# A change to a kernel

A Trainium2 kernel in raw Bass. Each change is traced through the code before it is run; then its result is given, and at the end why.

## The inputs

From the reference program:

~~~python
kernel_name = 'mk_flamingo_gated_d2_seqx_r4_a9d166'
~~~

The reference program's inputs, by name, type and shape:

~~~text
x: float32 [2, 512, 512]
ctx_2048: float32 [2, 1024, 512]
mask_BxS2_bk0: bool [2, 1024]
mask_1xSxS2_ff0: float32 [1, 512, 1024]
g_xattn: float32 [2]
g_ffn: float32 [2]
L0_ffn_w_gate_up: float32 [2816, 512]
L0_ffn_w_down: float32 [512, 1408]
L1_xattn_Wq: float32 [512, 2048]
L1_xattn_bq: float32 [2048]
L1_xattn_Wk: float32 [512, 512]
L1_xattn_bk: float32 [512]
L1_xattn_Wv: float32 [512, 512]
L1_xattn_bv: float32 [512]
L1_xattn_Wo: float32 [2048, 512]
L1_xattn_qn_w: float32 [128]
L1_xattn_kn_w: float32 [128]
L1_ffn_w_gate_up: float32 [4096, 512]
L1_ffn_w_down: float32 [512, 2048]
~~~

## The kernel

This version passes the check below. Parts that the changes do not touch are left out, as marked.

~~~python
from contextlib import ExitStack
from collections import namedtuple
import concourse.bass as bass
from concourse import mybir
P = 128
B, S, D, M = 2, 512, 512, 1024
KD = D // P
TB = S // P
NT = B * TB
MC = M // P
I0 = 1408
IC0 = I0 // P
NH, NKV, HD = 16, 4, 128
# ... lines 14 to 30 left out
AX = mybir.AxisListType.X
# ... lines 32 to 73 left out
def aggregate(dve, g, stat):
    for t in range(NT):
        dve.wait_ge(*stat.at(t + 1))
        dve.bn_aggr(g.mv[:, t, :], g.stats[:, t, :]).then_inc(stat.sem, 1)
def deviations(pool, g, stat, rstds):
    pool.wait_ge(*stat.at(2 * NT))
    pool.tensor_scalar(g.rstd[:, :], g.mv[:, :, 1], LN_EPS, 1.0, ALU.add, ALU.mult).then_inc(rstds.sem, 1)
    pool.wait_ge(*rstds.at(1))
    pool.tensor_tensor(g.rstd[:, :], g.rstd[:, :], g.neghalf[:, 0:NT], ALU.pow).then_inc(rstds.sem, 1)
# ... lines 83 to 111 left out
def weight_rows(a, i):
    gate_up = 2 * I0 // P
    if not isinstance(i, int) or i < NH:
        return a.qT[:, i, :]
    late = late_weights(a)
    return late.down[i - gate_up] if i >= gate_up else late.gate_up[:, i - NH, :]
def first_attention(nc, g, k, a, w):
# ... lines 119 to 121 left out
    with ExitStack() as ctx:
# ... lines 123 to 154 left out
        stat = sem("stat")
# ... lines 156 to 180 left out
        with nc.Block() as block:
# ... lines 182 to 202 left out
            def _(pool):
                constants(pool, g, made)
                for b in range(B):
                    t = slice(b * TB, (b + 1) * TB)
                    pool.wait_ge(stat, 2 * TB * (b + 1))
# ... lines 208 to 220 left out
            def _(act):
                act.wait_ge(gates_in, 32)
                act.activation(g.gates[:, :], gates_raw[:, :], ACT.Tanh).then_inc(tanhed, 1)
                def split_context(pieces):
                    for i in pieces:
                        src, dst = piece(i // NPIECE, i % NPIECE)
                        act.wait_ge(raw_in[i % RING], 16 * (i // RING + 1))
                        act.activation(dst[0], ring(i, dst[0]), ACT.Copy).then_inc(split_h, 1)
                split_context(range(KD))
                def copy_mask(t):
                    act.wait_ge(masks, 2 * B + 1)
                    act.activation(mask_add[:, :], mask_bias[:, t // TB, :], ACT.Copy).then_inc(mask_set, 1)
                def split_x(t):
                    act.wait_ge(x_turned, t + 1)
                    act.activation(xnT[0][:, :, :], psX[:, :, :], ACT.Copy).then_inc(xT_h, 1)
# ... lines 236 to 239 left out
                def split_p(t):
                    for j in range(2):
                        act.wait_ge(p_turned, 2 * t + j + 1)
                        act.activation(probsT[0][:, 4 * j:4 * j + 4, :].rearrange("p c q -> p (c q)"), psT[:, j, :],
                                       ACT.Copy).then_inc(pT_h, 1)
# ... lines 245 to 264 left out
                with act.Fori(2, NT - 2) as t:
# ... lines 266 to 269 left out
            def _(dve):
                def statistics(b):
                    for t in range(b * TB, (b + 1) * TB):
                        dve.wait_ge(x_in[b], 16 * TB)
                        dve.bn_stats(stats[:, t, :], g.x[:, t, :]).then_inc(stat, 1)
                    for t in range(b * TB, (b + 1) * TB):
                        dve.wait_ge(stat, t + b * TB + 1)
                        dve.bn_aggr(mv[:, t, :], stats[:, t, :]).then_inc(stat, 1)
# ... lines 278 to 301 left out
                def split_p(t):
                    for j in range(2):
                        dve.wait_ge(pT_h, 2 * t + j + 1)
                        c = slice(4 * j, 4 * j + 4)
# ... lines 306 to 310 left out
                for b in range(B):
                    dve.tensor_reduce(valid[:, b:b + 1], mask8[:, b, :], AX, ALU.max).then_inc(masks, 1)
# ... lines 313 to 326 left out
                def peaks(tiles):
                    for i in tiles:
                        if i % 4 == 0:
                            dve.wait_ge(w.lands[i // 4 if i < NH else 4], 16)
                        dve.tensor_reduce(w.peak[:, i:i + 1], weight_rows(a, i), AX, ALU.max, apply_absolute_value=True).then_inc(w.peaked, 1)
# ... lines 332 to 355 left out
                with dve.Fori(2, TB) as t:
# ... lines 357 to 362 left out
            def _(pe):
# ... lines 364 to 373 left out
                    for half in range(2):
                        for c in range(KD):
                            m = mm3(pe, psS[:, half * 512:(half + 1) * 512], [x[:, c, :] for x in xnT],
                                    [x[:, c, half * 512:(half + 1) * 512] for x in cT[b]], c == 0, c == KD - 1)
                    m.then_inc(scores, 1)
                def turn_p(t):
                    pe.wait_ge(p_normed, t + 1)
                    for j in range(2):
                        for c in range(4):
                            kc = 4 * j + c
                            m = pe.transpose(psT[:, j, c * P:(c + 1) * P], probs[:, kc * P:(kc + 1) * P], g.ident[:, :])
                        m.then_inc(p_turned, 1)
                def read(t, b):
                    if isinstance(t, int) and t == 0:
                        pe.wait_ge(split_l, NPIECE)
                    if b == 1:
                        pe.wait_ge(pool_done, POOL_LN + 2 * (NPIECE - KD))
                    for j in range(2):
                        pe.wait_ge(pT_h, 2 * t + j + 1)
                        pe.wait_ge(pT_l, 2 * t + j + 1)
                        if j == 0 and not (isinstance(t, int) and t == 0):
                            pe.wait_ge(added, t)
                        for c in range(4 * j, 4 * j + 4):
                            m = mm3(pe, psO[:, :], [x[:, c, :] for x in probsT], [x[:, c, :] for x in cN[b]], c == 0, c == MC - 1)
                    m.then_inc(read_out, 1)
                pe.wait_ge(made, 3)
                turn_x(0)
                keep_warm(pe, g, psO, 38)
                pe.wait_ge(split_l, KD)
                score(0, 0)
                turn_x(1)
                def step(t, b, b1, ahead2):
                    turn_p(t)
                    if b1 is not None:
                        score(t + 1, b1)
                    if ahead2:
                        turn_x(t + 2)
                    read(t, b)
                step(0, 0, 0, True)
                with pe.Fori(1, TB - 1) as t:
                    step(t, 0, 0, True)
                step(TB - 1, 0, 1, True)
                with pe.Fori(TB, NT - 2) as t:
                    step(t, 1, 1, True)
                step(NT - 2, 1, 1, False)
                step(NT - 1, 1, None, False)
def quantised_weights(nc, g, k, a, q, w):
    NB = 4
    NW = 2 * I0 // P
    ND = D // P
    with ExitStack() as ctx:
        sb, ps, sem = pools(nc, ctx)
        shifted = [sb(f"w_shifted{i}", [P, I0]) for i in range(NB)]
        whole = [sb(f"w_whole{i}", [P, I0], BF16) for i in range(NB)]
        psW = [ps(f"psW{i}", [P, 1024], BF16) for i in range(NB)]
        psV = [ps(f"psV{i}", [P, 1024], BF16) for i in range(2)]
        psB = [ps(f"psB{i}", [P, 4 * P]) for i in range(2)]
        scaled, inverted = sem("w_scaled"), sem("w_inverted")
        shift = sem("w_shift")
        rounded = sem("w_rounded")
        turned = sem("w_turned")
        spread = sem("w_spread")
        kept, down_kept = sem("w_kept"), sem("w_down_kept")
        spread_kept = sem("w_spread_kept")
        stat, rstds = norm_signals(g, 0)[:2]
        LAST = NW + ND
        groups = [range(i, min(i + 4, NW)) for i in range(0, NW, 4)] + [range(NW, LAST)]
        with nc.Block() as block:
            def width(i):
                return I0 if isinstance(i, int) and i >= NW else D
            def inverse_known(i):
                return 2 if isinstance(i, int) and i >= NW else 1
            @block.vector
            def _(dve):
                def scales(lo, hi, n):
                    dve.wait_ge(w.peaked, hi)
                    dve.tensor_scalar(w.scale[:, lo:hi], w.peak[:, lo:hi], 1.0 / QMAX, QEPS, ALU.mult, ALU.max).then_inc(scaled, 1)
                    dve.wait_ge(scaled, n)
                    dve.reciprocal(w.inverse[:, lo:hi], w.scale[:, lo:hi]).then_inc(inverted, 1)
                def keep(i, b):
# ... lines 454 to 459 stand in the diff
                    out, first = (q.wd_scale, NW) if tiles[0] >= NW else (q.wgu_scale, 0)
# ... lines 461 to 479 stand in the diff
                    act.wait_ge(inverted, inverse_known(i))
# ... lines 481 to 491 stand in the diff
                    for b in range(NB):
# ... lines 493 to 501 stand in the diff
                    wait_alone(pool, (shift, i + 1))
# ... lines 503 to 511 stand in the diff
                for n in range(NW // NB * NB, LAST):
                    whole_numbers(n, n % NB)
            @block.tensor
            def _(pe):
                def spread_scales(n):
                    tiles = groups[n]
                    if n >= 2:
                        pe.wait_ge(spread_kept, n - 1)
                    pe.wait_ge(scaled, inverse_known(tiles[0]))
                    for c, i in enumerate(tiles):
                        m = pe.matmul(psB[n % 2][:, c * P:(c + 1) * P], w.scale[:, i:i + 1].broadcast_to([P, P]), g.ident[:, :], start=True, stop=True)
                    m.then_inc(spread, 1)
                def turn(i, b):
                    down = isinstance(i, int) and i >= NW
# ... lines 526 to 532 stand in the diff
                        m = pe.transpose(dst, whole[b][:, c * P:(c + 1) * P], g.ident16[:, :])
                    m.then_inc(turned, 1)
                for n in range(NB):
                    turn(n, n)
                with pe.Fori(1, NW // NB) as j:
                    for b in range(NB):
                        turn(NB * j + b, b)
                for n in range(NW // NB * NB, NW):
                    turn(n, n % NB)
                for n in range(len(groups) - 1):
                    spread_scales(n)
                for n in range(NW, LAST):
                    turn(n, n % NB)
                spread_scales(len(groups) - 1)
def quantised_ffn(nc, g, k, a, q):
    W = [512, 512, I0 - 1024]
    AT = [0, 512, 1024]
    with ExitStack() as ctx:
        sb, ps, sem = pools(nc, ctx)
        xn = sb("q_xn", [P, D])
        x_shift = sb("q_x_shift", [P, D])
        x16 = sb("q_x16", [P, D], BF16)
        xT = [sb(f"q_xT{i}", [P, KD, P], BF16) for i in range(2)]
        px, sx, rx = (sb(f"q_{n}", [P, NT]) for n in ("px", "sx", "rx"))
        ph, sh, rh, hs, og = (sb(f"q_{n}", [P, NT]) for n in ("ph", "sh", "rh", "hs", "og"))
        gate = [sb(f"q_gate{i}", [P, 512]) for i in range(2)]
        gate_s = [sb(f"q_gate_silu{i}", [P, 512]) for i in range(2)]
        h = [sb(f"q_h{i}", [P, I0]) for i in range(2)]
        h_shift = [sb(f"q_h_shift{i}", [P, I0]) for i in range(2)]
        h16 = [sb(f"q_h16{i}", [P, I0], BF16) for i in range(2)]
        hT = sb("q_hT", [P, IC0, P], BF16)
        res = sb("q_res", [P, D])
        psG = [ps(f"psG{i}", [P, 512]) for i in range(2)]
        psU = [ps(f"psU{i}", [P, 512]) for i in range(2)]
        psX = ps("q_psX", [P, KD * P], BF16)
        psH = [ps(f"psH{i}", [P, 1024], BF16) for i in range(2)]
        psD = ps("psD", [P, D])
        _, rstds, normed, x_turned = norm_signals(g, 0)
        x_peaked, x_scaled, x_inverted = sem("q_x_peaked"), sem("q_x_scaled"), sem("q_x_inverted")
        x_shifted, x_rounded, x_kept = sem("q_x_shifted"), sem("q_x_rounded"), sem("q_x_kept")
        gates_done, ups_done = sem("q_gates_done"), sem("q_ups_done")
        gate_scaled, silued, weighted, multiplied = sem("q_gate_scaled"), sem("q_silued"), sem("q_weighted"), sem("q_multiplied")
        h_stats, h_ready = sem("q_h_stats"), sem("q_h_ready")
        h_shifted, h_rounded, h_turned, h_kept = sem("q_h_shifted"), sem("q_h_rounded"), sem("q_h_turned"), sem("q_h_kept")
        downed, rescaled, added = sem("q_downed"), sem("q_rescaled"), sem("q_added")
        first = lambda t, n: isinstance(t, int) and t < n
        def tiles(engine, step):
            def peeled(t):
                step(t, t % 2, t >= 2, t >= 1, t + 1 < NT, t + 2 < NT, t + 3 < NT)
            peeled(0)
            peeled(1)
            with engine.Fori(1, NT // 2 - 2) as j:
                step(2 * j, 0, True, True, True, True, True)
                step(2 * j + 1, 1, True, True, True, True, True)
            for t in range(NT - 4, NT):
                peeled(t)
        with nc.Block() as block:
            @block.sync
            def _(sp):
                load_context(sp, g, k, a, 0)
            @block.gpsimd
            def _(pool):
                def round_x(t):
                    wait_alone(pool, (x_shifted, t + 1))
                    if not first(t, 1):
                        wait_alone(pool, x_turned.at(t))
                    pool.tensor_scalar(x16[:, :], x_shift[:, :], -MAGIC, 1.0, ALU.add, ALU.mult).then_inc(x_rounded, 1)
                def weight(t, b, c):
                    s = (3 * b + c) % 2
                    wait_alone(pool, (silued, 3 * t + c + 1))
                    pool.tensor_tensor(gate_s[s][:, 0:W[c]], gate_s[s][:, 0:W[c]], q.wgu_scale[:, I0 + AT[c]:I0 + AT[c] + W[c]],
                                       ALU.mult).then_inc(weighted, 1)
                def round_h(t, b):
                    wait_alone(pool, (h_shifted, t + 1))
                    if not first(t, 2):
                        wait_alone(pool, (h_turned, t - 1))
                    pool.tensor_scalar(h16[b][:, :], h_shift[b][:, :], -MAGIC, 1.0, ALU.add, ALU.mult).then_inc(h_rounded, 1)
                def step(t, b, before2, before, after, after2, after3):
                    weight(t, b, 1)
                    weight(t, b, 2)
# ... lines 613 to 622 left out
            def _(dve):
                dve.wait_ge(*rstds.at(2))
                def norm_x(t):
# ... lines 626 to 629 left out
                    dve.tensor_reduce(col(px, t), xn[:, :], AX, ALU.max, apply_absolute_value=True).then_inc(x_peaked, 1)
# ... lines 631 to 646 left out
                def scales(t, b):
                    dve.wait_ge(multiplied, 3 * t + 3)
                    dve.tensor_reduce(col(ph, t), h[b][:, :], AX, ALU.max, apply_absolute_value=True).then_inc(h_stats, 1)
                    dve.wait_ge(h_stats, 4 * t + 1)
                    dve.tensor_scalar(col(ph, t), col(ph, t), col(sx, t), 1.0 / QMAX, ALU.mult, ALU.mult).then_inc(h_stats, 1)
                    dve.wait_ge(h_stats, 4 * t + 2)
                    dve.tensor_scalar(col(sh, t), col(ph, t), QEPS, None, ALU.max).then_inc(h_stats, 1)
                    dve.wait_ge(h_stats, 4 * t + 3)
                    dve.reciprocal(col(rh, t), col(sh, t)).then_inc(h_stats, 1)
                    dve.wait_ge(h_stats, 4 * t + 4)
                    dve.tensor_scalar(col(hs, t), col(rh, t), col(sx, t), None, ALU.mult).then_inc(h_ready, 1)
                    dve.tensor_scalar(col(og, t), col(sh, t), g.gates[:, 2:3], None, ALU.mult).then_inc(h_ready, 1)
# ... lines 659 to 666 left out
                def step(t, b, before2, before, after, after2, after3):
# ... lines 668 to 678 left out
                    scales(t, b)
# ... lines 680 to 686 left out
            def _(act):
                def shift_x(t):
# ... lines 689 to 691 left out
                    act.activation(x_shift[:, :], xn[:, :], ACT.Copy, bias=MAGIC, scale=col(rx, t)).then_inc(x_shifted, 1)
                def keep_x(t, b):
# ... lines 694 to 696 left out
                    act.activation(xT[b][:, :, :].rearrange("p c q -> p (c q)"), psX[:, :], ACT.Copy).then_inc(x_kept, 1)
# ... lines 698 to 703 left out
                def shift_h(t, b):
# ... lines 705 to 707 left out
                    act.activation(h_shift[b][:, :], h[b][:, :], ACT.Copy, bias=MAGIC, scale=col(hs, t)).then_inc(h_shifted, 1)
                def keep_h(t):
# ... lines 710 to 712 left out
                    act.activation(hT[:, 0:8, :].rearrange("p c q -> p (c q)"), psH[0][:, :], ACT.Copy).then_inc(h_kept, 1)
                    act.activation(hT[:, 8:IC0, :].rearrange("p c q -> p (c q)"), psH[1][:, 0:(IC0 - 8) * P], ACT.Copy).then_inc(h_kept, 1)
# ... lines 715 to 735 left out
            def _(pe):
# ... lines 737 to 753 left out
                def turn_h(t, b):
# ... lines 755 to 757 left out
                    for c in range(IC0):
                        m = pe.transpose(psH[c // 8][:, (c % 8) * P:(c % 8 + 1) * P], h16[b][:, c * P:(c + 1) * P], g.ident16[:, :])
                    m.then_inc(h_turned, 1)
                def down(t):
# ... lines 762 to 764 left out
                    for c in range(IC0):
                        m = pe.matmul(psD[:, :], hT[:, c, :], q.wdT[:, c, :], start=(c == 0), stop=(c == IC0 - 1))
# ... lines 767 to 792 left out
def load_gate_up(sp, g, k, a, c, r):
    for i in range(2):
        f = slice(i * I1 + c * P, i * I1 + (c + 1) * P) if isinstance(c, int) else ds(c * P + i * I1, P)
# ... lines 796 to 805 left out
def project(nc, g, k, a, m, b):
# ... lines 807 to 820 left out
    with ExitStack() as ctx:
# ... lines 822 to 841 left out
        NQ = len(qk)
        S_ = lambda name, per_batch: Signal(g, "c_" + name, per_batch, b)
# ... lines 844 to 849 left out
        stat, rstds, qw_made = S_("stat", 2 * TB), S_("rstds", 2), S_("qw_made", 1)
# ... lines 851 to 853 left out
        meaned, rooted, scaled, turned, kept_h = (S_(n, NQ) for n in ("meaned", "rooted", "scaled", "turned", "kept_h"))
# ... lines 855 to 861 left out
        def weight_piece(n):
            w, c = n // KD, n % KD
            rows_ = slice(c * P, (c + 1) * P)
# ... lines 865 to 867 left out
        with nc.Block() as block:
# ... lines 869 to 892 left out
            def _(pool):
                pool.wait_ge(*small_in.at(32))
                pool.tensor_scalar(qw[:, :], norm_w[:, 1:2], -(float(HD) ** -0.5), 1.0, ALU.mult, ALU.mult).then_inc(qw_made.sem, 1)
                pool.wait_ge(*stat.at(2 * TB))
                pool.tensor_scalar(rstd[:, :], mv[:, :, 1], LN_EPS, 1.0, ALU.add, ALU.mult).then_inc(rstds.sem, 1)
                pool.wait_ge(*rstds.at(1))
                pool.tensor_tensor(rstd[:, :], rstd[:, :], g.neghalf[:, 0:TB], ALU.pow).then_inc(rstds.sem, 1)
# ... lines 900 to 911 left out
            def _(act):
                def split_w(n):
# ... lines 914 to 920 left out
                    act.activation(w_hl[w % 2][0][:, c, :], landed(n), ACT.Copy).then_inc(w_h.sem, 1)
                def split_context(n):
                    act.wait_ge(*lands[n].at(32 if n < KD else 16))
                    act.activation(context(n)[0], a.v[:, n, :], ACT.Copy).then_inc(ctx_h.sem, 1)
# ... lines 925 to 927 left out
                def keep(u):
                    i = nth[u]
                    act.wait_ge(*turned.at(i + 1))
                    out = psT[i % 2][:, :].rearrange("p (h r) -> p h r", h=GROUP)
                    r = slice(row(u) * P, (row(u) + 1) * P)
                    if u == 0:
                        act.wait_ge(*w_l.at(KD))
                    if u < NK:
                        act.wait_ge(*small_in.at(32))
                        act.activation(a.kT[0][:, :, r], out, ACT.Copy, scale=norm_w[:, 0:1]).then_inc(kept_h.sem, 1)
                    else:
                        act.wait_ge(*qw_made.at(1))
                        h0 = (group(u) - 2) * GROUP
                        act.activation(a.qT[:, h0:h0 + GROUP, r], out, ACT.Copy, scale=qw[:, 0:1]).then_inc(kept_h.sem, 1)
                for u in range(UNITS + LAG):
# ... lines 943 to 947 left out
                    if u in nth:
# ... lines 949 to 954 left out
                        for j in range(GROUP):
                            c = slice(j * HD, (j + 1) * HD)
                            act.activation(squares[:, c], rows[:, u % 4, c], ACT.Square,
                                           accum_out=sums[:, i % 4, j:j + 1]).then_inc(squared.sem, 1)
                    if NK <= u < NK + TB:
                        t = u - NK
                        act.wait_ge(*x_turned.at(t + 1))
                        act.activation(xnT[0][:, :, t * P:(t + 1) * P], psX[:, :].rearrange("p (c q) -> p c q", c=KD), ACT.Copy).then_inc(x_h.sem, 1)
                    if u - LAG in nth:
                        keep(u - LAG)
            @block.vector
            def _(dve):
# ... lines 967 to 977 left out
                def norms():
                    for t in range(TB):
                        dve.bn_stats(stats[:, t, :], g.x[:, b * TB + t, :]).then_inc(stat.sem, 1)
                    for t in range(TB):
                        dve.wait_ge(*stat.at(t + 1))
                        dve.bn_aggr(mv[:, t, :], stats[:, t, :]).then_inc(stat.sem, 1)
                norms()
                def norm_x(t):
                    dve.wait_ge(*rstds.at(2))
# ... lines 987 to 989 left out
                for u in range(UNITS + LAG):
                    if u < UNITS:
# ... lines 992 to 996 left out
                        else:
                            out = rows[:, u % 4, :]
                            if nth[u] >= 4:
                                dve.wait_ge(*turned.at(nth[u] - 3))
# ... lines 1001 to 1016 left out
                    if 0 <= u - LAG - 1 < NK:
                        v = u - LAG - 1
                        dve.wait_ge(*kept_h.at(v + 1))
                        r = slice(v * P, (v + 1) * P)
# ... lines 1021 to 1030 left out
            def _(pe):
                def turn(u):
# ... lines 1033 to 1039 left out
                    mm.then_inc(turned.sem, 1)
                keep_warm(pe, g, psX, 40)
                for u in range(UNITS + LAG):
                    if u < UNITS:
# ... lines 1044 to 1053 left out
                        r = slice(row(u) * P, (row(u) + 1) * P)
# ... lines 1055 to 1071 left out
def attend(nc, g, k, a, m, b):
# ... lines 1073 to 1075 left out
    with ExitStack() as ctx:
# ... lines 1077 to 1090 left out
        S_ = lambda name, per_batch: Signal(g, "a_" + name, per_batch, b)
        wo_lands = out_landings(g, b)
        q_h, q_l, kept = S_("q_h", NH), S_("q_l", NH), S_("kept", NH)
# ... lines 1094 to 1106 left out
        def run(engine, prologue, step):
# ... lines 1108 to 1110 left out
            with engine.Fori(1, NKV - 1) as G:
# ... lines 1112 to 1117 left out
        with nc.Block() as block:
# ... lines 1119 to 1123 left out
            def _(pool):
# ... lines 1125 to 1131 left out
                def split_v(G, half):
                    c = slice(4 * half, 4 * half + 4)
# ... lines 1134 to 1166 left out
            def _(act):
# ... lines 1168 to 1175 left out
                def split_p(G, hh, c):
# ... lines 1177 to 1180 left out
                    act.activation(pT[c % 2][0][:, :], psT[c % 2][:, :], ACT.Copy).then_inc(pT_h.sem, 1)
# ... lines 1182 to 1185 left out
                def keep(G, hh):
                    act.wait_ge(*chunks.at(MC * (number(G, hh) + 1)))
                    act.activation(head_of(a.qT, G, hh), psO[hh % 2][:, :], ACT.Copy).then_inc(kept.sem, 1)
                def step(G, hh, last):
                    for t in range(QT):
                        split_p(G, hh, 2 * t)
                        split_p(G, hh, 2 * t + 1)
                        if t == 0 and not is_first(G, hh, 1):
                            keep(*((G, hh - 1) if hh else (G - 1, GROUP - 1)))
# ... lines 1195 to 1197 left out
                keep(NKV - 1, GROUP - 1)
            @block.vector
            def _(dve):
# ... lines 1201 to 1203 left out
                def split_v(G, half):
                    c = slice(4 * half, 4 * half + 4)
                    dve.wait_ge(*v_h.at(2 * G + half + 1))
                    hd = slice(G * HD, (G + 1) * HD) if isinstance(G, int) else ds(G * HD, HD)
# ... lines 1208 to 1258 left out
            def _(pe):
# ... lines 1260 to 1279 left out
                def read(G, hh, c):
# ... lines 1281 to 1284 left out
                    if c == 0:
                        if not is_first(G, hh, 2):
                            pe.wait_ge(*kept.at(number(G, hh) - 1))
# ... lines 1288 to 1304 left out
def project_out(nc, g, k, a, m, b):
    with ExitStack() as ctx:
# ... lines 1307 to 1312 left out
        S_ = lambda name, per_batch: Signal(g, "o_" + name, per_batch, b)
# ... lines 1314 to 1317 left out
        with nc.Block() as block:
# ... lines 1319 to 1329 left out
            def _(act):
                def split(h, s, r, turn):
# ... lines 1332 to 1334 left out
                    act.activation(w_hl[r][0][:, :], raw[:, s, :], ACT.Copy).then_inc(w_h.sem, 1)
                    act.activation(o_hl[r][0][:, :], a.qT[:, h, :], ACT.Copy).then_inc(o_h.sem, 1)
                for h in range(RAW):
                    split(h, h, h % 2, 0)
                with act.Fori(1, NH // RAW) as j:
# ... lines 1340 to 1342 left out
            def _(dve):
# ... lines 1344 to 1348 left out
                with dve.Fori(0, NH // RAW) as j:
# ... lines 1350 to 1358 left out
            def _(pe):
# ... lines 1360 to 1368 left out
                with pe.Fori(1, NH // 2 - 1) as j:
# ... lines 1370 to 1383 left out
def last_ffn(nc, g, k, a, out):
    with ExitStack() as ctx:
# ... lines 1386 to 1390 left out
        with ExitStack() as ctx1:
# ... lines 1392 to 1402 left out
            stat, rstds, normed, x_turned = norm_signals(g, 1)
            x_h, x_l = sem("f_x_h"), sem("f_x_l")
            gated, upped, silued, multiplied = (sem("f_" + n) for n in ("gated", "upped", "silued", "multiplied"))
            with nc.Block() as block:
                @block.sync
                def _(sp):
                    with sp.Fori(1, FC // RAW) as j:
# ... lines 1410 to 1415 left out
                def _(pool):
                    deviations(pool, g, stat, rstds)
                @block.scalar
                def _(act):
                    def split_w(c, s, turn):
# ... lines 1421 to 1424 left out
                        act.activation(w_hl[r][0][:, :, :, :].rearrange("p g c f -> p (g c f)"), raw[s][:, :, :, :].rearrange("p g c f -> p (g c f)"),
                                       ACT.Copy).then_inc(w_h, 1)
                    split_w(0, 0, 0)
                    split_w(1, 1, 0)
                    for t in range(NT):
                        act.wait_ge(*x_turned.at(t + 1))
                        act.activation(xnT[0][:, :, t * P:(t + 1) * P], psX[t % NX][:, :].rearrange("p (c q) -> p c q", c=KD), ACT.Copy).then_inc(x_h, 1)
# ... lines 1432 to 1440 left out
                    with act.Fori(0, FC // RAW - 1) as j:
# ... lines 1442 to 1449 left out
                def _(dve):
                    aggregate(dve, g, stat)
# ... lines 1452 to 1462 left out
                    dve.wait_ge(*rstds.at(2))
                    for t in range(NX):
                        norm_x(t)
                    for t in range(NT):
                        dve.wait_ge(x_h, t + 1)
                        r = slice(t * P, (t + 1) * P)
# ... lines 1469 to 1481 left out
                    with dve.Fori(0, FC // RAW - 1) as j:
# ... lines 1483 to 1490 left out
                def _(pe):
# ... lines 1492 to 1518 left out
                    with pe.Fori(1, FC // 2) as j:
                        for r in range(2):
                            gate_up(2 * j + r, r, False)
        with ExitStack() as ctx2:
# ... lines 1523 to 1527 left out
            with nc.Block() as block:
# ... lines 1529 to 1538 left out
                def _(act):
                    def split(c, s, turn):
# ... lines 1541 to 1544 left out
                        act.activation(d_hl[r][0][:, :], d_raw[:, s, :], ACT.Copy).then_inc(d_h, 1)
                        act.activation(h_hl[r][0][:, :], hid[:, c, :], ACT.Copy).then_inc(h_h, 1)
                    for c in range(RAW):
                        split(c, c, 0)
                    with act.Fori(1, FC // RAW) as j:
# ... lines 1550 to 1552 left out
                def _(dve):
# ... lines 1554 to 1559 left out
                    with dve.Fori(0, FC // RAW) as j:
# ... lines 1561 to 1567 left out
                def _(pe):
# ... lines 1569 to 1580 left out
                    with pe.Fori(1, FC // 2 - 1) as j:
# ... lines 1582 to 1585 left out
def flamingo_gated(nc, k, out):
    with ExitStack() as ctx:
# ... lines 1588 to 1594 left out
        w = record(lands=[sem(f"w_lands{i}") for i in range(6)], peaked=sem("w_peaked"),
                   **{n: sb("w_" + n, [P, NR]) for n in ("peak", "scale", "inverse")})
        a = shared(nc, pools(nc, a_ctx)[0], sb)
        with ExitStack() as ctx2:
            first_attention(nc, g, k, a, w)
            sb2, _, _ = pools(nc, ctx2)
            q = record(wguT=sb2("wguT", [P, KD, 2 * I0], BF16), wdT=sb2("wdT", [P, IC0, D], BF16),
# ... lines 1602 to 1639 left out
~~~

## The check

Each version is built for the chip and then run in the instruction-level simulator with its race detector on. The run must end, and the outputs must be finite and agree with the reference within bounds. A version can fail by a data race, a semaphore race, a deadlock, NaN or inf, wrong values, a read of memory that it has not written, or a refusal by the build. The simulator fills memory that was never written with NaN and refuses most reads of bytes that still belong to an earlier tile.

## Change 1, to the kernel above

~~~diff
--- before.py
+++ after.py
@@ -454,6 +454,11 @@
                     dve.wait_ge(turned, i + 1)
                     o = slice(i * P, (i + 1) * P) if isinstance(i, int) else ds(i * P, P)
                     dve.tensor_copy(q.wguT[:, :, o], psW[b][:, 0:KD * P].rearrange("p (c o) -> p c o", c=KD)).then_inc(kept, 1)
+                def keep_down(i, b):
+                    dve.wait_ge(turned, i + 1)
+                    o = slice((i - NW) * P, (i - NW + 1) * P)
+                    dve.tensor_copy(q.wdT[:, 0:8, o], psW[b][:, :].rearrange("p (c o) -> p c o", c=8)).then_inc(kept, 1)
+                    dve.tensor_copy(q.wdT[:, 8:IC0, o], psV[b % 2][:, 0:(IC0 - 8) * P].rearrange("p (c o) -> p c o", c=IC0 - 8)).then_inc(down_kept, 1)
                 def keep_scales(n):
                     tiles = groups[n]
                     dve.wait_ge(spread, n + 1)
@@ -461,19 +466,19 @@
                     dve.tensor_copy(out[:, (tiles[0] - first) * P:(tiles[-1] + 1 - first) * P], psB[n % 2][:, 0:len(tiles) * P]).then_inc(spread_kept, 1)
                 scales(0, NW, 1)
                 aggregate(dve, g, stat)
-                for i in range(NW, LAST):
-                    if i == NW:
+                for n in range(NW):
+                    keep(n, n % NB)
+                    if n % NB == 1 and n // NB < ND:
+                        i = NW + n // NB
                         dve.wait_ge(w.lands[5], 16 * ND)
-                    keep(i - NW, (i - NW) % NB)
-                    dve.tensor_reduce(w.peak[:, i:i + 1], weight_rows(a, i), AX, ALU.max, apply_absolute_value=True).then_inc(w.peaked, 1)
-                scales(NW, LAST, 2)
-                with dve.Fori(1, NW // NB) as j:
-                    for b in range(NB):
-                        keep(NB * j + b, b)
-                for n in range(NW // NB * NB, NW):
-                    keep(n, n % NB)
-                for n in range(len(groups)):
+                        dve.tensor_reduce(w.peak[:, i:i + 1], weight_rows(a, i), AX, ALU.max, apply_absolute_value=True).then_inc(w.peaked, 1)
+                        if i == LAST - 1:
+                            scales(NW, LAST, 2)
+                for n in range(len(groups) - 1):
                     keep_scales(n)
+                for n in range(NW, LAST):
+                    keep_down(n, n % NB)
+                keep_scales(len(groups) - 1)
             @block.scalar
             def _(act):
                 def round_up(i, b):
@@ -481,11 +486,6 @@
                     if not (isinstance(i, int) and i < NB):
                         act.wait_ge(rounded, i - NB + 1)
                     act.activation(shifted[b][:, 0:width(i)], weight_rows(a, i), ACT.Copy, bias=MAGIC, scale=col(w.inverse, i)).then_inc(shift, 1)
-                def keep(i, b):
-                    act.wait_ge(turned, i + 1)
-                    o = slice((i - NW) * P, (i - NW + 1) * P)
-                    act.activation(q.wdT[:, 0:8, o], psW[b][:, :].rearrange("p (c o) -> p c o", c=8), ACT.Copy).then_inc(down_kept, 1)
-                    act.activation(q.wdT[:, 8:IC0, o], psV[b % 2][:, 0:(IC0 - 8) * P].rearrange("p (c o) -> p c o", c=IC0 - 8), ACT.Copy).then_inc(down_kept, 1)
                 for n in range(NB):
                     round_up(n, n)
                 with act.Fori(1, NH // NB) as j:
@@ -493,9 +493,6 @@
                         round_up(NB * j + b, b)
                 for n in range(NH, LAST):
                     round_up(n, n % NB)
-                    if n > NW:
-                        keep(n - 1, (n - 1) % NB)
-                keep(LAST - 1, (LAST - 1) % NB)
             @block.gpsimd
             def _(pool):
                 def whole_numbers(i, b):
@@ -503,9 +500,9 @@
                     if not (isinstance(i, int) and i < NB):
                         wait_alone(pool, (turned, i - NB + 1))
                     pool.tensor_scalar(whole[b][:, 0:width(i)], shifted[b][:, 0:width(i)], -MAGIC, 1.0, ALU.add, ALU.mult).then_inc(rounded, 1)
-                deviations(pool, g, stat, rstds)
                 for n in range(NB):
                     whole_numbers(n, n)
+                deviations(pool, g, stat, rstds)
                 with pool.Fori(1, NW // NB) as j:
                     for b in range(NB):
                         whole_numbers(NB * j + b, b)
@@ -526,7 +523,7 @@
                     if not (isinstance(i, int) and i < NB):
                         pe.wait_ge(kept, i - NB + 1)
                     if down and i >= NW + 2:
-                        pe.wait_ge(down_kept, 2 * (i - 1 - NW))
+                        pe.wait_ge(down_kept, i - 1 - NW)
                     pe.wait_ge(rounded, i + 1)
                     for c in range(width(i) // P):
                         dst = psW[b][:, c * P:(c + 1) * P] if c < 8 else psV[b % 2][:, (c - 8) * P:(c - 7) * P]
~~~

### Trace

1. The diff, hunk by hunk.
   - DVE gains `keep_down(i, b)`: it copies `psW[b]` to `q.wdT[:, 0:8, o]` (increment `kept`) and `psV[b % 2]` to `q.wdT[:, 8:IC0, o]` (increment `down_kept`).
   - DVE's main sequence becomes 22 unrolled `keep`s, with a `tensor_reduce` after n = 1, 5, 9, 13 and `scales(NW, LAST, 2)` after the last. Then come `keep_scales` 0..5, four `keep_down`s and `keep_scales(6)`.
   - ACT loses its `keep` and the three lines that called it.
   - Pool moves `deviations` behind `whole_numbers(0..3)`.
   - PE's wait on `down_kept` drops from `2 * (i - 1 - NW)` to `i - 1 - NW`.

2. Constants: KD = 4, NB = 4, NH = 16, NW = 2*1408/128 = 22, ND = 4, LAST = 26, IC0 = 11, NT = 8. `groups` has six ranges from `range(0, 22, 4)` plus `range(22, 26)`, so seven entries.

3. Is `keep_down` legal and in bounds? `psW[b][:, :]` has 1024 bf16 columns, which is 8 x 128. `psV` gives (11 - 8)*128 = 384, which is 3 x 128. The destinations are [P, 8, 128] and [P, 3, 128]. For i = 22 `o` is 0:128, and for i = 25 it is 384:512, inside D = 512. VectorE may read PSUM at any dtype, as the Trainium skill's PSUM page states, and the output is SBUF. Legal.

4. Does every `scales` wait still count correctly? `scales(0, NW, 1)` waits `peaked` 22, the increments made by the earlier `peaks`. The four new ones come later on the same queue, so they cannot meet that wait early. With n = 1, 5, 9, 13, i = NW + n // NB is 22, 23, 24, 25. Thus `peaked` reaches 26, the reductions fill columns 22..25, and `i == LAST - 1` is true at n = 13. `wait_ge(w.peaked, hi)` with hi = 26 stands before the read of `w.peak[:, 22:26]`. `scaled` becomes 2 and `inverted` becomes 2. n = 17 and 21 have n // NB = 4 and 5 and are skipped. Each reduction waits on `w.lands[5]` at 64 first, so the down rows have landed.

5. Can ACT and DVE block each other over `inverted`? ACT's `round_up(22, 2)` waits `inverted` 2, which needs DVE past `keep(13)`. `keep(13)` waits `turned` 14, hence `rounded` 14 and `shift` 14. ACT issues shifts 0..21 with `inverted` 1 alone. The chain never asks for tile 22, so no cycle forms.

6. Steady pipeline, tile 9, slot 1. ACT waits `rounded` 6 before `shifted[1]`. Pool waits `shift` 10 and `turned` 6. PE waits `kept` 6, then `rounded` 10. DVE `keep(9)` waits `turned` 10 and makes `kept` 10. `kept` 6 means tile 5 was copied out of `psW[1]`. DVE now interleaves a reduction after it, which only delays.

7. Does the moved `deviations` starve Pool or DVE? It waits `stat.at(2 * NT)`, reached by `aggregate`, which DVE issues before any `keep`. `aggregate` needs the earlier block's statistics and DVE's own `scales(0, NW, 1)`, nothing of Pool. `whole_numbers(0..3)` need `shift` 1..4, which follow `inverted` 1, so neither order can stall. It touches `g.rstd`, `g.mv` and `g.neghalf`; the neighbours touch `whole` and `shifted`, so there is no shared memory. The reader of `rstd` in the printed code, `quantised_ffn`, still waits `rstds.at(2)`.

8. PE against DVE at the tail. PE runs turns 0..21, then `spread_scales` 0..5, turns 22..25, `spread_scales(6)`.
   - `spread_scales(0)` and (1) need no `spread_kept`. n = 2 waits `spread_kept` 1, and n = 5 waits 4.
   - DVE reaches `keep_scales(0)` after `keep(21)`, which needs `turned` 22, before which PE waits only on `kept` 18. It then serves 0..5 in order.
   - `psB[n % 2]` is rewritten by n only after `keep_scales(n - 2)`, since n - 1 increments cover it.
   - `spread_scales(6)` waits `spread_kept` 5, which is `keep_scales(4)`, the last reader of `psB[0]`. DVE's `keep_scales(6)` waits `spread` 7.
   Both orders match, so the tail drains.

9. Is `down_kept` still right at half the count? `turn(24)` waits `down_kept` 1. One increment per tile now comes from the `psV` copy, so 1 means `keep_down(22)` has finished reading `psV[0]`, the buffer tile 24 writes. `turn(25)` waits 2, which is tile 23 and `psV[1]`. Exact.

10. Could the extra `kept` increments admit a turn too early? `turn(22)` waits `kept` 19, `turn(23)` 20, `turn(24)` 21, `turn(25)` 22. These are tiles 18, 19, 20, 21, the former occupants of `psW[2]`, [3], [0], [1]. All increments are on DVE in tile order, with `keep_down` adding 23..26 afterwards, so no increment stands in for another.

11. Two engines in one PSUM bank? `psW` and `psV` are 2 KiB each and `psB` is 512 fp32 = 2 KiB; 4 + 2 + 2 = 8 banks. While DVE copies `psV[0]` for tile 22, PE may turn tile 23 into `psW[3]` and `psV[1]`, different banks. With ACT's `keep` gone, ACT touches no PSUM here. `keep_down`'s second copy has no wait of its own, but `wait_ge(turned, i + 1)` ahead of both holds the queue, and `turned` is put on the tile's last transpose. The skill's TensorE page says matmuls complete in program order, so the earlier `psW` transposes are also done.

12. What left with ACT's `keep`? Its `turned` waits protected only its own copies. `round_up` guards `shifted` by `rounded`, and Pool guards `whole` by `turned`; both remain. The final writer of `q.wdT` is now DVE, in the same block as the `q.wguT` and scale copies, and its readers come in the later `quantised_ffn` block. Nothing in this block writes the late down rows that ACT reads, and ACT reaches them only past `inverted` 2, itself behind the landing wait.

13. Weighing: the riskiest new access is `turn(24)` rewriting `psV[0]` under the reduced count. `pe.wait_ge(down_kept, i - 1 - NW)` paired with the single increment on the `psV` copy closes it. The interleaving that could have deadlocked, `inverted` 2 behind `keep(13)`, needs only tiles ACT shifts on `inverted` 1. No fault remains on the printed lines, so the version should pass.

Verdict before the run: it passes the check (chance of passing: 93 in 100).

### Result

The version passed the check.

## Why change 1 passed

A near version deadlocked:

~~~text
DeadlockException: Deadlock detected!
simulate(): machine quiescent with 17 timeline(s) still parked — deadlock:
  core 0 I-1149: parked on SemWait { wait: SyncWait { sync_type: semaphore, id: 145, ant_name: Some("w_turned"), wait_mode: sem_ge_imm, wait_value: Some(23), wait_reg: None }, receive_overhead_ns: 7 }
  core 0 I-1454: parked on SemWait { wait: SyncWait { sync_type: semaphore, id: 149, ant_name: Some("w_spread_kept"), wait_mode: sem_ge_imm, wait_value: Some(1), wait_reg: None }, receive_overhead_ns: 12 }
[cut]
~~~

From that version to this one:

~~~diff
--- before.py
+++ after.py
@@ -475,8 +475,9 @@
                         if i == LAST - 1:
                             scales(NW, LAST, 2)
+                for n in range(len(groups) - 1):
+                    keep_scales(n)
                 for n in range(NW, LAST):
                     keep_down(n, n % NB)
-                for n in range(len(groups)):
-                    keep_scales(n)
+                keep_scales(len(groups) - 1)
             @block.scalar
             def _(act):
~~~

The change could most easily have broken in the order of DVE's tail against PE's. PE runs `spread_scales(0)` to `spread_scales(5)` before `turn(22)`. For n = 2 it first meets `pe.wait_ge(spread_kept, n - 1)`, a wait for 1, and only `keep_scales(0)` on DVE makes that increment. `keep_down(22)` opens with `dve.wait_ge(turned, i + 1)`, a wait for 23, which only PE's `turn(22)` can meet.

The rule comes from the code: each engine's wait must be met by work the other issues before its own blocked wait. `for n in range(len(groups) - 1):` with `keep_scales(n)` ahead of the `keep_down` loop satisfies it. The last `keep_scales` stays behind, as PE's last `spread_scales` stands behind its late turns.

The near version ran `keep_down` first. Its message shows exactly these two waits: I-1149 parked on `w_turned` 23, I-1454 on `w_spread_kept` 1. DVE waits for tile 22's turn, PE for the first kept scales, and neither moves. The message names the semaphores and values; that they belong to DVE and PE follows from the code. The other parked timelines are cut from the message.

The reduced `down_kept` count matches one increment per tile and is in order by the code. No run of a version with a wrong count there is shown.

On a chip. No chip run of this version is shown, and a pass in the simulator leaves that open.

The trace in hindsight. The forecast was right. Step 8 decided it: it follows PE's `spread_kept` waits against DVE's `keep_scales` order and finds both orders match; the near version's message confirms that this place deadlocks when reversed.

False in step 8: "before which PE waits only on `kept` 18". `turn(21)` also waits `rounded` 22, by `pe.wait_ge(rounded, i + 1)`; the step's conclusion stands, since Pool and ACT supply it.

Step 13 names `turn(24)` and the `inverted` chain as the risky places, while the deadlock a near version met lies in step 8's order.

Step 4 rests on left-out calls of `peaks` for the first 22 increments, and step 7 on the earlier block's statistics. The pass settles that neither stalls in the simulator.

To carry over. When copies move to another engine's in-order queue, line up that queue's waits with the producer's issue order at the tail: here `keep_scales(0)` to `keep_scales(3)` must precede `keep_down(22)`, because PE's spreads of the first six groups wait for them (`spread_kept` 1 to 4) before its late turns.
